# A change to a kernel

A Trainium2 kernel in raw Bass. Each change is traced through the code before it is run; then its result is given, and at the end why.

## The inputs

From the reference program:

~~~python
kernel_name = 'mk_adj_resnorm_d4_adj_64_3a7f29'
~~~

The reference program's inputs, by name, type and shape:

~~~text
x: float32 [3327, 64]
adj: float32 [3327, 3327]
L0_gnn_W: float32 [2, 128, 64]
L1_gnn_t: float32 [1]
L2_gnn_weight: float32 [64, 64]
L2_gnn_bias: float32 [64]
L3_gnn_W: float32 [64, 64]
L3_gnn_Theta: float32 [64, 64]
L3_gnn_Wq: float32 [64, 64]
L3_gnn_bq: float32 [64]
L3_gnn_Wv: float32 [64, 64]
L3_gnn_bv: float32 [64]
~~~

## The kernel

This version passes the check below. Parts that the changes do not touch are left out, as marked.

~~~python
from contextlib import ExitStack
import concourse.bass as bass
import numpy as np
from concourse import mybir
F32 = mybir.dt.float32
BF16 = mybir.dt.bfloat16
I16 = mybir.dt.int16
I8 = mybir.dt.int8
ALU = mybir.AluOpType
ACT = mybir.ActivationFunctionType
X = mybir.AxisListType.X
RMAX = bass.bass_isa.ReduceOp.max
RADD = bass.bass_isa.ReduceOp.add
N = 3327
D = 64
P = 128
NB = (N + P - 1) // P
NP = NB * P
HALF = NP // 2
HB = NB // 2
RING = 4
EARLY_RING = 8
BANK = 512
# ... lines 24 to 31 stand in the diff
HUGE = 1e30
NEIGHBOURS = 100
DECAY_SHIFT = 27
MARK = 1 << 14
THETA0, THETA_MAX, LAM = 0.000244, 0.0003, 0.1
EARLY_WEIGHTS = ["w0_agg", "w0_self", "w1_agg", "w1_self", "decay_w"]
# ... lines 38 to 41 left out
BASE = {}
_n = 0
for _name, _count in PASSES:
    BASE[_name] = _n
# ... lines 46 to 48 left out
DESCENDING = {"hop1"}
AGGS = ["hop0", "hop1", "ode", "decay", "edge0", "down0", "up0", "edge1", "down1", "up1"]
PRODUCTS = ["att0", "cos0", "att1", "cos1"]
# ... lines 52 to 63 left out
def steps_of(name):
    return 3 * RING if name.startswith("att") else RING
def piece_place(name, k, c):
    if name.startswith("att"):
        return (4 * k + c) % 3, 3
    return ((0, 2), (1, 2), (2, 5), (0, 3))[c] if k % 2 == 0 else ((1, 3), (2, 3), (0, 3), (1, 3))[c]
# ... lines 70 to 72 left out
def build_program(nc, adj, adj_t, x_nodes, x_feat, early_weights, late_weights, rows, bq, consts, decay_consts, x_kept, out):
    ctx = ExitStack()
    with ctx:
        def sb(name, cols, dt):
            return ctx.enter_context(nc.sbuf_tensor(name, [P, cols], dt))
        def sem(name):
            return ctx.enter_context(nc.semaphore(name))
# ... lines 80 to 83 left out
        pairs = sb("pairs", 2 * NP, F32)
        prod = [pairs[:, i * NP:(i + 1) * NP] for i in range(2)]
        agg_f = pairs[:, 0:HALF]
# ... lines 87 to 96 stand in the diff
            off[0] += words
            return a
# ... lines 99 to 128 stand in the diff
        decay_bias, value_bias, query_bias = rowt[:, 0:D], rowt[:, D:2 * D], rowt[:, 2 * D:2 * D + 1]
        cst = sb("cst", 2 * P + 2 * NB, F32)
        ident, twice = cst[:, 0:P], cst[:, P:2 * P]
        real, not_real = cst[:, 2 * P:2 * P + NB], cst[:, 2 * P + NB:2 * P + 2 * NB]
        ident_b = sb("ident_b", P, BF16)
        zeros_b = sb("zeros_b", P, BF16)
        ones_b = sb("ones_b", BANK, BF16)
# ... lines 136 to 138 left out
        small = {n: sb(n, NB, F32) for n in
                 ("mean", "var", "structural", "colsum", "imp", "comp", "blocked", "norm", "rnorm",
                  "conn", "node_z", "node_e", "dv", "edeg")}
        tiny = {n: sb(n, 1, F32) for n in ("pmax", "gmax", "ngmax", "psum_", "gsum", "thr", "query_shift")}
# ... lines 143 to 149 left out
        ps = ctx.enter_context(nc.psum_tensor("ps", [P, 8 * BANK], F32))
        def bank(b, cols=BANK, at=0):
            return ps[:, b * BANK + at:b * BANK + at + cols]
        def by_half(t):
# ... lines 154 to 171 stand in the diff
        early_loaded = [sem(f"early_loaded{i}") for i in range(EARLY_RING)]
        block_done = sem("block_done")
        stat_ready = sem("stat_ready")
        const_loaded = sem("const_loaded")
        consts_made = sem("consts_made")
        consts_cast = sem("consts_cast")
        evac_act = sem("evac_act")
        evac_dve = sem("evac_dve")
# ... lines 180 to 198 left out
        kept_read = sem("kept_read")
        proj_psum = sem("proj_psum")
        proj_read = sem("proj_read")
# ... lines 202 to 223 stand in the diff
        exp_done = sem("exp_done")
        rz_done = sem("rz_done")
        rz_ready = sem("rz_ready")
        row_cut = sem("row_cut")
        pruned = sem("pruned")
# ... lines 229 to 249 left out
        block = ctx.enter_context(nc.Block())
# ... lines 251 to 270 left out
        def slot_of(name, k):
            return place_of(name, k)[0]
        @block.sync
        def _(sp):
            sp.dma_start(xw[:, :], x_nodes).then_inc(const_loaded, 16)
            sp.dma_start(xt, x_feat).then_inc(const_loaded, 16)
            sp.dma_start(cst[:, :], consts).then_inc(const_loaded, 16)
            sp.dma_start(early_wt, early_weights).then_inc(const_loaded, 16)
# ... lines 279 to 285 stand in the diff
                def load(k, i):
                    n = BASE[name] + k
                    row = i * (-ring * P) + (NB - 1 - k) * P if down_rows else i * (ring * P) + k * P
                    row = row if isinstance(row, int) else sp.snap(row)
                    used = n + 1 + EARLY_RING - ring
                    sp.wait_ge(block_done, EARLY_RING + EARLY if name == "edge0" and k < 2 else i * ring + used)
                    slot, loaded, _ = place_of(name, k)
                    if quarter is None:
                        src, dst = source[bass.ds(row, P), :], slot[:, :]
                    else:
                        src = source[bass.ds(row, P), :].rearrange("p (h n) -> p h n", h=2)
# ... lines 297 to 313 left out
            for it in range(2):
# ... lines 315 to 323 left out
                if it == 1:
                    sp.wait_ge(down_ready, 2)
                    sp.dma_start(xw[:, :], x_kept).then_inc(kept, 16)
                stream(f"up{it}", adj_t)
            sp.wait_ge(out_ready, 1)
            sp.dma_start(out, blocks3(cur[:, :])[:, :, :]).then_inc(stored, 16)
            sp.wait_ge(stored, 16)
        @block.gpsimd
        def _(pool):
            pool.memset(zeros_b[:, :], 0.0).then_inc(consts_made, 1)
            pool.memset(ones_b[:, :], 1.0).then_inc(consts_made, 1)
# ... lines 335 to 345 stand in the diff
                    pool.wait_ge(block_done, i * ring + (BASE[name] + k + EARLY_RING - 1))
                    at = i * (-ring * D) + (NB - 1 - k) * D if name in DESCENDING else i * (ring * D) + k * D
                    pool.tensor_copy(stat[:, k % 2 * D:(k % 2 + 1) * D], source[:, bass.ds(at, D)])\
                        .then_inc(stat_ready, 1)
                each_block(pool, copy, ring)
            def feed_decay(q):
                def copy(k, i):
                    pool.wait_ge(decay_used, i * EARLY_RING + (q * NB + k + 3))
                    at = i * (-EARLY_RING * 3 * D) + (NB - 1 - k) * 3 * D
                    pool.tensor_copy(stat3[k % 2], support3[:, bass.ds(at, 3 * D)]).then_inc(stat_ready, 1)
# ... lines 356 to 370 left out
            pool.wait_ge(support_ready, 1)
            feed_decay(0)
            feed_decay(1)
# ... lines 374 to 390 stand in the diff
                feed(f"down{it}", cur)
                pool.wait_ge(up_ready, it + 1)
                feed(f"up{it}", cur)
        @block.tensor
        def _(pe):
            pe.sem_inc(block_done, EARLY_RING)
            pe.sem_inc(piece_read, 5)
# ... lines 398 to 405 left out
            def mm(o, l, r, start=True, stop=True):
                return pe.matmul(o, l, r, start=start, stop=stop, skip_group_check=True)
            def aggregate(name, pruned_base=None, between=None):
                ring = ring_of(name)
                def step(k, i):
                    if pruned_base is None:
                        slot = landed(pe, name, k, i)
                    else:
                        slot = slot_of(name, k)
                        pe.wait_ge(pruned, i * ring + (pruned_base + k + 1))
                    pe.wait_ge(stat_ready, i * ring + (stats_before[name] + k + 1))
                    s = stat[:, k % 2 * D:(k % 2 + 1) * D]
                    for o, w in HALF_CHUNKS:
                        for h in range(2):
                            last = mm(ps[h * D:(h + 1) * D, o:o + w], s, slot[:, h * HALF + o:h * HALF + o + w],
                                      start=k == 0)
                    last.then_inc(block_done, 1)
# ... lines 423 to 429 stand in the diff
                with pe.Fori(0, (NB - first) // ring) as i:
                    for k in range(first, first + ring):
                        step(k, i)
            def fold(e, right, first=4, also=None):
                pe.wait_ge(evac_act, e + 1)
                pe.wait_ge(evac_dve, e + 1)
                return to_nodes(agg_f, right, first, also)
            def to_nodes(left, right, first, also=None):
                for b in range(HB):
                    o = ps[:, first * BANK + b * P:first * BANK + (b + 1) * P]
                    last = mm(o, left[:, b * P:(b + 1) * P], right, stop=also is None)
                    if also is not None:
                        last = mm(o, xt[:, b * P:(b + 1) * P], also, start=False)
                return last
            def to_features(source, first):
                for b in range(HB):
                    for h in range(2):
                        last = mm(ps[h * D:(h + 1) * D, first * BANK + b * P:first * BANK + (b + 1) * P],
                                  source[:, (h * HB + b) * D:(h * HB + b + 1) * D], ident)
                return last
            def on_both_partition_halves(left, right, h, first):
# ... lines 451 to 462 stand in the diff
            aggregate("hop0")
            fold(0, W["w0_agg"], also=W["w0_self"]).then_inc(folded, 1)
            features_round(1)
# ... lines 466 to 475 left out
            for q in range(2):
# ... lines 477 to 490 left out
                def step(k, i, last_block=False, q=q, marks=marks, own_bits=own_bits):
# ... lines 492 to 507 left out
                    last.then_inc(decay_used, 1)
# ... lines 509 to 514 left out
                with pe.Fori(0, NB // EARLY_RING) as i:
                    for k in range(EARLY_RING):
                        step(k, i)
# ... lines 518 to 524 stand in the diff
                sums = name.startswith("att")
                for b in (6, 7):
# ... lines 527 to 542 stand in the diff
                        pe.wait_ge(rz_ready, i * steps + (g // 2 * NB + k + 1))
                        moving, s = prod[k % 2], rz32[:, k % 2 * 32:(k % 2 + 1) * 32]
                    else:
                        pe.wait_ge(pruned, i * RING + (g // 2 * 2 * NB + k + 1))
                        moving, s = slot_of(name, k), ones32[:, :]
                    for c, (o, w) in enumerate(ROW_CHUNKS):
                        r = c % 4
                        w = min(w, N - o)
                        last = mm(ps[32 * r:32 * r + 32, (6 + c // 4) * BANK:(6 + c // 4) * BANK + w], s,
                                  moving[:, o:o + w], start=False)
                    last.then_inc(product_free if sums else block_done, 1)
                    return last
                for k in range(2):
                    for c in range(4):
                        piece(k, 0, c)
                if sums:
                    with pe.Fori(0, NB // steps) as i:
                        for k in range(2, 2 + steps):
                            piece(k, i, 0)
                            columns(k - 2, i)
                            piece(k, i, 1)
                            piece(k, i, 2)
                            piece(k, i, 3)
                else:
                    def block(k, i, last_block=False):
                        piece(k, i, 3)
                        if not last_block:
                            piece(k + 1, i, 0)
                            piece(k + 1, i, 1)
                        columns(k - 2, i)
                        if not last_block:
                            piece(k + 1, i, 2)
                    for c in range(3):
                        piece(2, 0, c)
                    with pe.Fori(0, NB // RING - 1) as i:
                        for k in range(2, 2 + RING):
                            block(k, i)
# ... lines 580 to 592 stand in the diff
                                        ident)
                last.then_inc(colsum_t, 1)
            for it in range(2):
# ... lines 596 to 600 left out
                def between(k, it=it):
                    if k == 1:
                        on_both_partition_halves(W["query_w"], xt, 0, 4).then_inc(query_half, 1)
                    elif k == 5:
                        pe.wait_ge(query_f32, 2 * it + 1)
                        on_both_partition_halves(W["query_w"], xt, 1, 4).then_inc(query_half, 1)
# ... lines 607 to 645 stand in the diff
                pe.wait_ge(up_ready, it + 1)
                def turn(k, i, c, it=it):
                    o, w = HALF_CHUNKS[c]
                    if c == 0:
                        pe.wait_ge(col_ready, i * RING + (it * NB + k + 1))
                    pe.wait_ge(up_pruned, i * (4 * RING) + (4 * (it * NB + k) + c + 1))
                    for h in range(2):
                        for t in range(0, w, P):
                            last = mm(bank(4 + 2 * (c % 2) + h, P, t),
# ... lines 655 to 679 left out
        def _(act):
            def evac(n_done, e):
                act.wait_ge(block_done, EARLY_RING + n_done)
                act.activation(agg_f[:, 0:2 * BANK], ps[:, 0:2 * BANK], ACT.Copy).then_inc(evac_act, 1)
# ... lines 684 to 709 left out
            for q in range(2):
                def relu(k, i, q=q):
                    act.wait_ge(decay_used, i * EARLY_RING + (q * NB + k + 3))
                    for c, (o, w) in enumerate(QUART_CHUNKS):
                        act.wait_ge(tri_done, i * (4 * EARLY_RING) + (4 * (q * NB + k) + 2 * c + 1))
                        dst = decay[k % 2].bitcast(I16)[:, o:o + w]
                        act.activation(dst, bank(c, w), ACT.Relu).then_inc(relu_act, 1)
                each_block(act, relu, EARLY_RING)
# ... lines 718 to 745 stand in the diff
                                   accum_out=rowsum[:, k % 2:k % 2 + 1]).then_inc(exp_done, 1)
                each_block(act, lambda k, i: exps(k, i, 2 * it))
                def node_exp(r):
# ... lines 749 to 767 stand in the diff
                    act.wait_ge(row_cut, i * RING + (it * NB + k + 1))
# ... lines 769 to 775 stand in the diff
                root(small["dv"][:, :], small["node_z"][:, :], deg_sq, it + 1, deg_rt)
                evac(BASE[f"up{it}"], 5 + 3 * it)
                act.wait_ge(down_ready, it + 1)
                def columns(k, i):
                    act.wait_ge(signs_t, i * (4 * RING) + (4 * (it * NB + k) + 4))
                    at = i * (RING * P) + k * P
                    dst = sign_cols[k % 2].rearrange("p (b n) -> p b n", b=NB)
                    act.activation(dst, signs3[:, :, bass.ds(at, P)], ACT.Copy).then_inc(col_ready, 1)
# ... lines 784 to 788 left out
        def _(dve):
            links = [0]
            def link(ins):
                links[0] += 1
                ins.then_inc(dve_chain, 1)
                dve.wait_ge(dve_chain, links[0])
            def evac(n_done, cols=HALF - 2 * BANK):
                dve.wait_ge(block_done, EARLY_RING + n_done)
                dve.tensor_copy(agg_f[:, 2 * BANK:HALF], ps[:, 2 * BANK:HALF]).then_inc(evac_dve, 1)
# ... lines 798 to 801 left out
            def layernorm():
# ... lines 803 to 806 left out
                for h in range(2):
                    b = slice(h * HB, (h + 1) * HB)
                    dve.tensor_tensor(s[:, b], s[:, b], per_node(mean[:, :])[:, b], ALU.subtract).then_inc(centred, 1)
                for h in range(2):
                    b = slice(h * HB, (h + 1) * HB)
                    dve.wait_ge(squared, 2 * lns[0] + h + 1)
                    last = dve.tensor_reduce(mean[:, b], q[:, b], axis=X, op=ALU.add)
                link(last)
                dve.tensor_scalar(mean[:, :], mean[:, :], 1.0 / D, None, ALU.mult).then_inc(ln_var, 1)
                lns[0] += 1
                dve.wait_ge(ln_sd, lns[0])
                link(dve.reciprocal(small["var"][:, :], small["var"][:, :]))
# ... lines 819 to 826 stand in the diff
            dve.wait_ge(tanh_done, 1)
            link(dve.tensor_tensor(scr_a, scr_a, xw[:, :], ALU.add))
# ... lines 829 to 872 left out
            dve.tensor_copy(agg_f[:, QUART:HALF], bank(6, QUART)).then_inc(evac_dve, 1)
            dve.wait_ge(folded, 4)
            dve.wait_ge(biased, 1)
            link(dve.tensor_tensor(by_half(scr_a), node_psum(0), by_half(scr_b), ALU.add))
# ... lines 877 to 892 stand in the diff
                    landed(dve, name, k, i * (steps // RING))
# ... lines 894 to 905 stand in the diff
                g, steps = PRODUCTS.index(name), steps_of(name)
                dve.wait_ge(piece_read, i * (4 * steps) + ((g * NB + k) * 4 + 4 + 5))
                one = slice(k % 2, k % 2 + 1)
                dve.tensor_reduce(negmax[:, one], max4[:, 4 * (k % 2):4 * (k % 2) + 4], axis=X, op=ALU.max, negate=True)\
                    .then_inc(negmax_ready, 1)
                if name.startswith("att"):
                    dve.memset(gates[:, 8 + k % 2:9 + k % 2], 0.0).then_inc(block_done, 1)
# ... lines 913 to 916 left out
                def block(k, i):
                    product_piece(name, k, i, 0)
                    if finish is not None:
                        scale(k - 1, i)
                    product_piece(name, k, i, 1)
                    if finish is None:
                        scale(k - 1, i)
                    product_piece(name, k, i, 2)
                    product_piece(name, k, i, 3)
                    product_max(name, k, i)
                    if finish is not None:
                        finish(k - 1, i)
# ... lines 929 to 939 left out
            def column_sums(g, dst):
                dve.wait_ge(colsum_t, g + 1)
                for h, rows_, cols, at in ((0, (0, 4), 3, 0), (1, (0, 2), 3, 12), (1, (2, 4), 4, 18)):
                    v = bank(6 + h).rearrange("p (s r z) -> p r s z", r=4, z=32)[:, rows_[0]:rows_[1], 0:cols, 0]
                    o = dst[:, at:at + (rows_[1] - rows_[0]) * cols].rearrange("p (r s) -> p r s", s=cols)
                    last = dve.tensor_copy(o, v)
                return last
            def node_softmax(r, threshold, dst):
                dve.tensor_reduce(tiny["pmax"][:, :], small["node_z"][:, :], axis=X, op=ALU.max).then_inc(part_max, 1)
                dve.wait_ge(all_max, r + 1)
                dve.tensor_scalar(tiny["ngmax"][:, :], tiny["gmax"][:, :], -1.0, None, ALU.mult).then_inc(soft_bias, 1)
                dve.wait_ge(all_sum, r + 1)
                link(dve.tensor_scalar(tiny["thr"][:, :], tiny["gsum"][:, :], threshold, None, ALU.mult))
                link(dve.tensor_scalar(dst, small["node_e"][:, :], tiny["thr"][:, :], None, ALU.is_ge))
            for it in range(2):
# ... lines 955 to 961 stand in the diff
                dve.tensor_copy(by_half(xw[:, :]), node_psum(4)).then_inc(proj_read, 1)
                dve.wait_ge(proj_read, it + 1)
                link(dve.tensor_tensor(scr_b, xw[:, :], xw[:, :], ALU.mult))
                link(dve.tensor_reduce(S["imp"], blocks3(scr_b), axis=X, op=ALU.add))
                dve.tensor_scalar(S["imp"], S["imp"], 1e-16, None, ALU.max).then_inc(struct_sq, 1)
# ... lines 967 to 980 stand in the diff
                    dve.wait_ge(rz_done, i * steps + (it * NB + k + 1))
# ... lines 982 to 993 stand in the diff
                link(dve.tensor_scalar(S["imp"], S["structural"], 0.5, None, ALU.mult))
                link(dve.scalar_tensor_tensor(out=S["imp"], in0=S["colsum"], scalar=0.5 / N, in1=S["imp"],
                                              op0=ALU.mult, op1=ALU.add))
                link(dve.tensor_tensor(S["imp"], S["imp"], real, ALU.mult))
# ... lines 998 to 1020 stand in the diff
                    at = bass.ds(i * RING + k, 1)
                    dve.scalar_tensor_tensor(out=cut[:, one], in0=rowsum[:, one], scalar=th_edge,
                                             in1=S["blocked"][:, at], op0=ALU.mult, op1=ALU.add).then_inc(row_cut, 1)
                def prune(k, i):
                    one = slice(k % 2, k % 2 + 1)
                    at = bass.ds(i * RING + k, 1)
                    slot = slot_of(f"cos{it}", k)
                    dve.wait_ge(row_cut, i * RING + (it * NB + k + 1))
# ... lines 1029 to 1086 left out
def kernel(x, adj, L0_gnn_W, L1_gnn_t, L2_gnn_weight, L2_gnn_bias, L3_gnn_W, L3_gnn_Theta, L3_gnn_Wq, L3_gnn_bq,
# ... lines 1088 to 1092 left out
    def nodes(a):
        return np.ascontiguousarray(a.reshape(NB, P, -1).transpose(1, 0, 2).reshape(P, -1))
    x, adj = f(x), f(adj)
    xp = np.zeros((NP, D), np.float32)
# ... lines 1097 to 1102 stand in the diff
        t = np.zeros((P, P), np.float32)
        t[:D, :D] = t[D:, D:] = m
        return t
    early = np.concatenate([twice_diagonal(m) for m in
                            (w0[0, :D], w0[0, D:], w0[1, :D], w0[1, D:], f(L2_gnn_weight))], 1)
    late = np.concatenate([twice_diagonal(m) for m in (f(L3_gnn_W), f(L3_gnn_Theta), f(L3_gnn_Wv))]
                          + [np.tile(f(L3_gnn_Wq), (2, 2))], 1)
# ... lines 1110 to 1112 left out
    twice = np.tile(np.eye(D, dtype=np.float32), (2, 2))
    real = np.ones((P, NB), np.float32)
    real[N - (NB - 1) * P:, NB - 1] = 0
    consts = np.concatenate([eye, twice, real, np.where(real > 0, 0, -HUGE).astype(np.float32)], 1)
# ... lines 1117 to 1123 stand in the diff
    args = [nc.dram_tensor(n, a.shape, F32, kind="ExternalInput").ap() for n, a in arrays.items()]
    kept = nc.dram_tensor("x_kept", (P, NB * D), F32, kind="Internal").ap()
    out = nc.dram_tensor("out", (P, NB, D), F32, kind="ExternalOutput").ap()
# ... lines 1127 to 1130 left out
~~~

## The check

Each version is built for the chip and then run in the instruction-level simulator with its race detector on. The run must end, and the outputs must be finite and agree with the reference within bounds. A version can fail by a data race, a semaphore race, a deadlock, NaN or inf, wrong values, a read of memory that it has not written, or a refusal by the build. The simulator fills memory that was never written with NaN and refuses most reads of bytes that still belong to an earlier tile.

## Change 1, to the kernel above

~~~diff
--- before.py
+++ after.py
@@ -24,8 +24,7 @@
 HALF_CHUNKS = [(o, min(BANK, HALF - o)) for o in range(0, HALF, BANK)]
 QUART = HALF // 2
 QUART_CHUNKS = [(o, min(BANK, QUART - o)) for o in range(0, QUART, BANK)]
-PIECE = NP // 4
-PIECES = [(o, min(PIECE, NP - o)) for o in range(0, NP, PIECE)]
+PIECE = HALF // 4
 ROW_CHUNKS = [(3 * P * c, 3 * P) for c in range(6)] + [(18 * P, 4 * P), (22 * P, 4 * P)]
 LO, HI = slice(0, D), slice(D, P)
 LN_EPS = 1e-5
@@ -87,10 +86,9 @@
         col_rows = pairs[:, HALF:HALF + 2 * BANK]
         xw = sb("xw", NB * D, F32)
         cur = sb("cur", NB * D, F32)
-        right12 = sb("right12", NP, BF16)
-        right21 = sb("right21", NP, BF16)
-        right31 = sb("right31", NP, BF16)
-        cos13 = cur[:, :].bitcast(BF16)
+        hats = sb("hats", NP + HALF, F32)
+        hat_left, hat_right = hats[:, 0:NP], hats[:, NP:NP + HALF]
+        early_b, late_b, decay_b = (hats[:, i * HALF:(i + 1) * HALF].bitcast(BF16) for i in range(3))
         off = [0]
         def work(words):
             a = arena[:, off[0]:off[0] + words]
@@ -99,30 +97,22 @@
         xt = work(HALF)
         scr_a = work(NB * D)
         scr_b = work(NB * D)
-        full = work(NP)
-        rest = work(NP)
-        part1 = work(NP // 2).bitcast(BF16)
-        part2 = work(NP // 2).bitcast(BF16)
-        part3 = work(NP // 2).bitcast(BF16)
-        query12 = work(NP // 2).bitcast(BF16)
-        query13 = work(NP // 2).bitcast(BF16)
+        query = work(NP)
+        edge_right = work(HALF)
+        diagonals = work(HALF).bitcast(BF16)
         assert off[0] <= NB * NP // 4
         early_slots = slots + [arena[:, NB * NP // 4 - i * NP:NB * NP // 4 - (i - 1) * NP]
                                for i in range(1, EARLY_RING - RING + 1)]
-        hat12, hat21 = (full[:, i * NP // 2:(i + 1) * NP // 2].bitcast(BF16) for i in range(2))
-        hat31, hat13 = (rest[:, i * NP // 2:(i + 1) * NP // 2].bitcast(BF16) for i in range(2))
-        diagonals = part1
-        mask_row = part2
-        support3 = full.bitcast(BF16)[:, 0:NB * 3 * D]
+        support3 = query.bitcast(BF16)[:, 0:NB * 3 * D]
         nbr = [pairs[:, HALF + i * QUART:HALF + (i + 1) * QUART].bitcast(BF16) for i in range(4)]
         decay = [pairs[:, HALF + (4 + i) * QUART:HALF + (5 + i) * QUART] for i in range(2)]
-        tri = right31[:, 0:P]
-        rest_tri = right31[:, P:2 * P]
-        start_bits = right31[:, 2 * P:3 * P]
-        stat3 = [right31[:, (3 + 2 * i) * P:(3 + 2 * i) * P + 3 * D] for i in range(2)]
-        sign_cols = [right12[:, :], right21[:, :]]
+        tri = decay_b[:, 0:P]
+        rest_tri = decay_b[:, P:2 * P]
+        start_bits = decay_b[:, 2 * P:3 * P]
+        stat3 = [decay_b[:, (3 + 2 * i) * P:(3 + 2 * i) * P + 3 * D] for i in range(2)]
+        sign_cols = [early_b, late_b]
         wt = sb("wt", len(LATE_WEIGHTS) * P, F32)
-        early_wt = right12[:, :].bitcast(F32)[:, 0:len(EARLY_WEIGHTS) * P]
+        early_wt = hats[:, 0:len(EARLY_WEIGHTS) * P]
         W = {n: t[:, i * P:(i + 1) * P] for names, t in ((EARLY_WEIGHTS, early_wt), (LATE_WEIGHTS, wt))
              for i, n in enumerate(names)}
         rowt = sb("rowt", 2 * D + 1, F32)
@@ -154,18 +144,16 @@
             return t.rearrange("p (h b d) -> p h b d", h=2, d=D)
         def node_psum(first):
             return ps[:, first * BANK:first * BANK + NB * D].rearrange("p (b h d) -> p h b d", h=2, d=D)
-        def halves_psum():
-            return ps[:, :].rearrange("p (h n) -> p h n", h=2)[:, :, 0:HALF]
-        def two(t):
-            return t.rearrange("p (h n) -> p h n", h=2)
         def per_node(t):
             return t.unsqueeze(2).to_broadcast([P, NB, D])
         def per_node4(t):
             return t.rearrange("p (h b) -> p h b", h=2).unsqueeze(3).to_broadcast([P, 2, HB, D])
         def per_feature4(t):
             return t.unsqueeze(1).unsqueeze(1).to_broadcast([P, 2, HB, D])
-        def stacked(t):
-            return t.rearrange("p (b c d) -> p b c d", c=2, d=D)
+        def pieces3(t, c):
+            return t[:, 0:NP].rearrange("p (h n) -> p h n", h=2)[:, :, c * PIECE:(c + 1) * PIECE]
+        def pieces_psum(buf):
+            return ps[:, 2 * buf * BANK:2 * (buf + 1) * BANK].rearrange("p (h n) -> p h n", h=2)[:, :, 0:PIECE]
         def blocks3(t):
             return t.rearrange("p (b d) -> p b d", d=D)
         slot_loaded = [sem(f"slot_loaded{i}") for i in range(RING)]
@@ -202,22 +190,15 @@
         struct_sq = sem("struct_sq")
         struct_done = sem("struct_done")
         query_f32 = sem("query_f32")
-        parts = sem("parts")
-        cut_act = sem("cut_act")
-        stack_act = sem("stack_act")
-        cut_ready = sem("cut_ready")
-        pool_chain = sem("pool_chain")
-        hat_parts = sem("hat_parts")
-        turned = sem("turned")
-        turned_dve = sem("turned_dve")
-        turned_act = sem("turned_act")
+        shift_ready = sem("shift_ready")
+        hat_ready = sem("hat_ready")
+        hat_psum = sem("hat_psum")
+        hat_copied = sem("hat_copied")
         diagonal_ready = sem("diagonal_ready")
         mask_psum = sem("mask_psum")
-        mask_ready = sem("mask_ready")
         right_ready = sem("right_ready")
         query_half = sem("query_half")
         value_psum = sem("value_psum")
-        dup_psum = sem("dup_psum")
         piece_ready = sem("piece_ready")
         piece_read = sem("piece_read")
         negmax_ready = sem("negmax_ready")
@@ -279,7 +260,7 @@
             sp.dma_start(wt[:, :], late_weights).then_inc(const_loaded, 16)
             sp.dma_start(rowt[:, 0:2 * D], rows).then_inc(const_loaded, 16)
             sp.dma_start(rowt[:, 2 * D:2 * D + 1], bq).then_inc(const_loaded, 16)
-            sp.dma_start(full[:, 0:2 * P], decay_consts).then_inc(const_loaded, 16)
+            sp.dma_start(query[:, 0:2 * P], decay_consts).then_inc(const_loaded, 16)
             def stream(name, source, quarter=None):
                 ring = ring_of(name)
                 down_rows = quarter is not None or name in DESCENDING
@@ -335,11 +316,6 @@
             pool.memset(ones32[:, :], 1.0).then_inc(consts_made, 1)
             pool.memset(start_bits, -float(MARK - NEIGHBOURS * P) / P).then_inc(consts_made, 1)
             pool.memset(eps_t[:, :], LN_EPS).then_inc(consts_made, 1)
-            steps = [0]
-            def linked(ins):
-                steps[0] += 1
-                ins.then_inc(pool_chain, 1)
-                pool.wait_ge(pool_chain, steps[0])
             def feed(name, source):
                 ring = ring_of(name)
                 def copy(k, i):
@@ -374,17 +350,6 @@
             for it in range(2):
                 pool.wait_ge(value_ready, it + 1)
                 feed(f"edge{it}", scr_a)
-                pool.wait_ge(cut_ready, 2 * it + 2)
-                hat = blocks3(scr_a)
-                p1, p2, p3 = stacked(hat12)[:, :, 0], stacked(hat12)[:, :, 1], stacked(hat31)[:, :, 0]
-                linked(pool.tensor_tensor(hat, blocks3(cur[:, :]), per_node(small["rnorm"][:, :]), ALU.mult))
-                linked(pool.tensor_copy(p1, hat))
-                linked(pool.tensor_tensor(hat, hat, p1, ALU.subtract))
-                linked(pool.tensor_copy(p2, hat))
-                linked(pool.tensor_tensor(p3, hat, p2, ALU.subtract))
-                for dst, part, src in ((hat21, 0, p2), (hat21, 1, p1), (hat31, 1, p1), (hat13, 0, p1), (hat13, 1, p3)):
-                    last = pool.tensor_copy(stacked(dst)[:, :, part], src)
-                last.then_inc(hat_parts, 1)
                 node_softmax(2 * it)
                 node_softmax(2 * it + 1)
                 pool.wait_ge(down_ready, it + 1)
@@ -423,7 +388,7 @@
                 if between is None:
                     each_block(pe, step, ring)
                     return
-                first = 10
+                first = 22
                 for k in range(first):
                     step(k, 0)
                     between(k)
@@ -451,12 +416,6 @@
                 for o, w in HALF_CHUNKS:
                     last = mm(bank(first, w, o), left[h * D:(h + 1) * D, :], right[h * D:(h + 1) * D, o:o + w])
                 return last
-            def to_stack(source, half, first):
-                dst = ps[:, first * BANK:(first + 2) * BANK].bitcast(BF16)
-                for b in range(HB):
-                    at = (half * HB + b) * P
-                    last = pe.transpose(dst[:, b * P:(b + 1) * P], source[:, at:at + P], ident_b[:, :])
-                last.then_inc(turned, 1)
             def features_round(r):
                 pe.wait_ge(x_ready, r)
                 to_features(cur[:, :], 0).then_inc(xt_psum, 1)
@@ -518,7 +477,7 @@
                 step(NB - 2, 0)
                 step(NB - 1, 0, last_block=True)
             fold(3, ident, first=0).then_inc(folded, 1)
-            def product(name, left12, left13, before_sums=None, after_sums=None):
+            def product(name, left, right):
                 it = PRODUCTS.index(name) // 2
                 steps = steps_of(name)
                 g = PRODUCTS.index(name)
@@ -527,16 +486,13 @@
                     mm(bank(b), zeros_b[:, :], ones_b[:, :])
                 def piece(k, i, c):
                     at = i * (steps * P) + k * P
-                    o, w = PIECES[c]
                     buf, ago = piece_place(name, k, c)
                     if not sums and k == 0:
                         pe.wait_ge(right_ready, 2 * it + c // 2 + 1)
                     pe.wait_ge(piece_read, i * (steps * 4) + ((g * NB + k) * 4 + c + 1 - ago + 5))
-                    for n, (left, right) in enumerate(((left12, right12), (left12, right21), (left13, right31))):
-                        for s in range(0, w, BANK):
-                            v = min(BANK, w - s)
-                            last = mm(bank(2 * buf, v, s), left[:, bass.ds(at, P)], right[:, o + s:o + s + v],
-                                      start=n == 0)
+                    for h, side in enumerate((LO, HI)):
+                        last = mm(bank(2 * buf + h, PIECE), left[side, bass.ds(at, P)],
+                                  right[side, c * PIECE:(c + 1) * PIECE])
                     last.then_inc(piece_ready, 1)
                 def columns(k, i):
                     if sums:
@@ -580,13 +536,9 @@
                     for k in range(NB - RING, NB):
                         block(k, 0, last_block=k == NB - 1)
                 columns(NB - 2, 0)
-                if before_sums is not None:
-                    pe.wait_ge(piece_read, (g + 1) * NB * 4 + 5)
-                    before_sums()
                 columns(NB - 1, 0)
+                pe.wait_ge(piece_read, (g + 1) * NB * 4 + 5)
                 mm(bank(5, 1), zeros_b[:, :], ones_b[:, 0:1]).then_inc(colsum_psum, 1)
-                if after_sums is not None:
-                    after_sums()
                 pe.wait_ge(colsum_sbuf, g + 1)
                 for t in range(8):
                     last = pe.transpose(ps[:, 6 * BANK + t * P:6 * BANK + (t + 1) * P], col_rows[:, t * P:(t + 1) * P],
@@ -607,39 +559,28 @@
                     elif k == 9:
                         pe.wait_ge(query_f32, 2 * it + 2)
                         to_nodes(xt, W["hyper_w"], 4).then_inc(proj_psum, 1)
+                    elif k == 13:
+                        pe.wait_ge(proj_read, it + 1)
+                        pe.wait_ge(hat_ready, it + 1)
+                        to_features(scr_b, 4).then_inc(hat_psum, 1)
+                    elif k == 16:
+                        pe.wait_ge(hat_copied, 3 * it + 1)
+                        on_both_partition_halves(twice, hat_right, 0, 4).then_inc(hat_psum, 1)
+                    elif k == 19:
+                        pe.wait_ge(hat_copied, 3 * it + 2)
+                        on_both_partition_halves(twice, hat_right, 1, 4).then_inc(hat_psum, 1)
                 aggregate(f"edge{it}", between=between)
                 pe.wait_ge(evac_act, 5 + 3 * it)
                 pe.wait_ge(evac_dve, 5 + 3 * it)
-                pe.wait_ge(proj_read, it + 1)
+                pe.wait_ge(hat_copied, 3 * it + 3)
+                product(f"att{it}", query, edge_right)
+                pe.wait_ge(diagonal_ready, it + 1)
                 for h in range(2):
-                    last = on_both_partition_halves(twice, agg_f, h, 4 * h)
-                last.then_inc(dup_psum, 1)
-                pe.wait_ge(cut_ready, 2 * it + 2)
-                def first_stack(it=it):
-                    pe.wait_ge(hat_parts, it + 1)
-                    to_stack(hat12, 0, 0)
-                    to_stack(hat12, 1, 2)
-                def second_stack(it=it):
-                    to_stack(hat21, 0, 4)
-                    pe.wait_ge(turned_dve, 4 * it + 1)
-                    to_stack(hat21, 1, 0)
-                product(f"att{it}", query12, query13, first_stack, second_stack)
-                pe.wait_ge(turned_dve, 4 * it + 2)
-                to_stack(hat31, 0, 2)
-                pe.wait_ge(turned_act, 4 * it + 1)
-                to_stack(hat31, 1, 4)
-                pe.wait_ge(turned_act, 4 * it + 2)
-                to_stack(hat13, 0, 0)
-                pe.wait_ge(turned_act, 4 * it + 3)
-                to_stack(hat13, 1, 2)
-                for h, (first, taken, n) in enumerate(((4, turned_act, 4), (0, turned_dve, 4))):
-                    pe.wait_ge(diagonal_ready, 2 * it + h + 1)
-                    pe.wait_ge(taken, 4 * it + n)
                     for o, w in HALF_CHUNKS:
-                        last = mm(bank(first, w, o), ones_b[:, 0:P], diagonals[:, h * HALF + o:h * HALF + o + w])
-                    last.then_inc(mask_psum, 1)
-                pe.wait_ge(mask_ready, 2 * it + 2)
-                product(f"cos{it}", right12, cos13)
+                        last = mm(ps[h * D:(h + 1) * D, o:o + w], ones_b[:, 0:D],
+                                  diagonals[:, h * HALF + o:h * HALF + o + w])
+                last.then_inc(mask_psum, 1)
+                product(f"cos{it}", hat_left, hat_right)
                 aggregate(f"down{it}", pruned_base=(2 * it + 1) * NB)
                 fold(5 + 3 * it, ident).then_inc(folded, 1)
                 name = f"up{it}"
@@ -718,28 +659,20 @@
             act.wait_ge(decay_used, 4 + 2 * NB)
             act.activation(agg_f[:, 0:QUART], bank(4, QUART), ACT.Copy).then_inc(evac_act, 1)
             layernorm_root()
-            def first_parts(n, stacks):
-                act.wait_ge(cut_act, n)
-                for dst, side in stacks:
-                    last = act.activation(dst[side, :], part1[side, :], ACT.Copy)
-                last.then_inc(stack_act, 1)
             for it in range(2):
                 features(2 + it)
-                act.wait_ge(parts, it + 1)
+                act.wait_ge(shift_ready, it + 1)
                 for h in range(2):
                     act.wait_ge(query_half, 2 * it + h + 1)
-                    act.activation(full[:, h * HALF:(h + 1) * HALF], bank(4, HALF), ACT.Identity,
+                    act.activation(query[:, h * HALF:(h + 1) * HALF], bank(4, HALF), ACT.Identity,
                                    bias=tiny["query_shift"][:, :], scale=D ** -0.5).then_inc(query_f32, 1)
-                act.wait_ge(query_f32, 2 * it + 2)
-                act.activation(part1, full, ACT.Copy).then_inc(cut_act, 1)
-                first_parts(2 * it + 1, ((query12, LO), (query13, LO)))
                 root(small["structural"][:, :], small["imp"][:, :], struct_sq, it + 1, struct_done)
                 root(small["norm"][:, :], small["rnorm"][:, :], norm_sq, it + 1, norm_rt)
-                evac(BASE[f"att{it}"], 4 + 3 * it)
-                act.wait_ge(dup_psum, it + 1)
-                act.wait_ge(cut_ready, 2 * it + 1)
-                act.activation(two(part1), halves_psum(), ACT.Copy).then_inc(cut_act, 1)
-                first_parts(2 * it + 2, ((right12, LO), (right21, HI), (right31, HI)))
+                for n, dst in enumerate((hat_right, hat_left[:, 0:HALF], hat_left[:, HALF:NP])):
+                    act.wait_ge(hat_psum, 3 * it + n + 1)
+                    act.activation(dst, bank(4, HALF), ACT.Copy).then_inc(hat_copied, 1)
+                act.wait_ge(block_done, EARLY_RING + BASE[f"att{it}"])
+                act.activation(edge_right[:, 0:2 * BANK], ps[:, 0:2 * BANK], ACT.Copy).then_inc(evac_act, 1)
                 def exps(k, i, g):
                     act.wait_ge(negmax_ready, i * RING + (g * NB + k + 1))
                     act.activation(prod[k % 2][:, 0:N], prod[k % 2][:, 0:N], ACT.Exp, bias=negmax[:, k % 2:k % 2 + 1],
@@ -749,19 +682,7 @@
                     act.wait_ge(soft_bias, r + 1)
                     act.activation(small["node_e"][:, :], small["node_z"][:, :], ACT.Exp, bias=tiny["ngmax"][:, :],
                                    accum_out=tiny["psum_"][:, :]).then_inc(part_sum, 1)
-                def take(dst, h, first, n):
-                    act.wait_ge(turned, 8 * it + n)
-                    act.activation(dst[:, h * HALF:(h + 1) * HALF], ps[:, first * BANK:(first + 2) * BANK].bitcast(BF16)
-                                   [:, 0:HALF], ACT.Copy).then_inc(turned_act, 1)
-                take(right21, 0, 4, 3)
-                take(right21, 1, 0, 4)
-                take(right31, 0, 2, 5)
                 node_exp(2 * it)
-                take(right31, 1, 4, 6)
-                for h in range(2):
-                    act.wait_ge(mask_psum, 2 * it + h + 1)
-                    act.activation(mask_row[:, h * HALF:(h + 1) * HALF], bank(4 - 4 * h, HALF), ACT.Copy)\
-                        .then_inc(mask_ready, 1)
                 def exp_and_sign(k, i):
                     g = 2 * it + 1
                     exps(k, i, g)
@@ -769,7 +690,6 @@
                     at = i * (RING * NP) + k * NP
                     act.activation(signs[:, bass.ds(at, N)], prod[k % 2][:, 0:N], ACT.Sign,
                                    bias=cut[:, k % 2:k % 2 + 1], scale=-1.0).then_inc(product_free, 1)
-                act.wait_ge(turned, 8 * it + 8)
                 act.wait_ge(right_ready, 2 * it + 2)
                 each_block(act, exp_and_sign)
                 node_exp(2 * it + 1)
@@ -819,8 +739,8 @@
                 return dve.tensor_tensor(blocks3(cur[:, :]), s, per_node(small["var"][:, :]), ALU.mult)
             dve.wait_ge(const_loaded, 8 * 16)
             dve.tensor_copy(ident_b[:, :], ident).then_inc(consts_cast, 1)
-            dve.tensor_copy(tri, full[:, 0:P]).then_inc(consts_cast, 1)
-            dve.tensor_copy(rest_tri, full[:, P:2 * P]).then_inc(consts_cast, 1)
+            dve.tensor_copy(tri, query[:, 0:P]).then_inc(consts_cast, 1)
+            dve.tensor_copy(rest_tri, query[:, P:2 * P]).then_inc(consts_cast, 1)
             evac(BASE["hop1"])
             features(0)
             evac(BASE["ode"])
@@ -877,16 +797,6 @@
             link(layernorm())
             dve.tensor_scalar(cur[:, (NB - 1) * D:NB * D], cur[:, (NB - 1) * D:NB * D], real[:, NB - 1:NB], None,
                               ALU.mult).then_inc(x_ready, 1)
-            def cut_parts(source, as_halves, stacks, n):
-                dve.wait_ge(cut_act, n)
-                shape = two if as_halves else (lambda t: t)
-                link(dve.tensor_tensor(shape(rest), source, shape(part1), ALU.subtract))
-                link(dve.tensor_copy(part2, rest))
-                link(dve.tensor_tensor(part3, rest, part2, ALU.subtract))
-                dve.wait_ge(stack_act, n)
-                for dst, side, src in stacks:
-                    last = dve.tensor_copy(dst[side, :], src[side, :])
-                last.then_inc(cut_ready, 1)
             def product_piece(name, k, i, c):
                 g, steps = PRODUCTS.index(name), steps_of(name)
                 if c == 0:
@@ -894,12 +804,10 @@
                     dve.wait_ge(product_free, i * steps + (g * NB + k + 1))
                     if name.startswith("cos") and k >= 2:
                         dve.wait_ge(pruned, i * steps + ((g - 1) * NB + k - 1))
-                o, w = PIECES[c]
-                w = min(w, N - o)
                 dve.wait_ge(piece_ready, i * (4 * steps) + ((g * NB + k) * 4 + c + 1))
                 dve.memset(gates[:, 4 * (k % 2) + c:4 * (k % 2) + c + 1], 0.0)
-                dve.tensor_tensor_reduce(out=prod[k % 2][:, o:o + w], in0=bank(2 * piece_place(name, k, c)[0], w),
-                                         in1=slot_of(name, k)[:, o:o + w], scale=1.0, scalar=-3.0e38, op0=ALU.mult,
+                dve.tensor_tensor_reduce(out=pieces3(prod[k % 2], c), in0=pieces_psum(piece_place(name, k, c)[0]),
+                                         in1=pieces3(slot_of(name, k), c), scale=1.0, scalar=-3.0e38, op0=ALU.mult,
                                          op1=ALU.max, accum_out=max4[:, 4 * (k % 2) + c:4 * (k % 2) + c + 1])\
                     .then_inc(piece_read, 1)
             def product_max(name, k, i):
@@ -955,7 +863,7 @@
                 th_comp, th_edge, th_node = thresholds(it)
                 S = {n: t[:, :] for n, t in small.items()}
                 features(2 + it)
-                dve.tensor_scalar(tiny["query_shift"][:, :], query_bias, D ** -0.5, None, ALU.mult).then_inc(parts, 1)
+                dve.tensor_scalar(tiny["query_shift"][:, :], query_bias, D ** -0.5, None, ALU.mult).then_inc(shift_ready, 1)
                 dve.wait_ge(value_psum, it + 1)
                 dve.tensor_tensor(by_half(scr_a), node_psum(0), per_feature4(value_bias), ALU.add).then_inc(value_ready, 1)
                 dve.wait_ge(proj_psum, it + 1)
@@ -967,14 +875,13 @@
                 link(dve.tensor_tensor(scr_b, cur[:, :], cur[:, :], ALU.mult))
                 link(dve.tensor_reduce(S["rnorm"], blocks3(scr_b), axis=X, op=ALU.add))
                 dve.tensor_scalar(S["rnorm"], S["rnorm"], 1e-16, None, ALU.max).then_inc(norm_sq, 1)
-                cut_parts(full, False, ((query12, HI, part2), (query13, HI, part3)), 2 * it + 1)
                 dve.wait_ge(norm_rt, it + 1)
                 link(dve.tensor_scalar(S["rnorm"], S["norm"], 1e-8, None, ALU.max))
                 link(dve.reciprocal(S["rnorm"], S["rnorm"]))
-                evac(BASE[f"att{it}"])
-                dve.wait_ge(dup_psum, it + 1)
-                cut_parts(halves_psum(), True, ((right12, HI, part2), (right21, LO, part2), (right31, LO, part3)),
-                          2 * it + 2)
+                dve.tensor_tensor(blocks3(scr_b), blocks3(cur[:, :]), per_node(S["rnorm"]), ALU.mult)\
+                    .then_inc(hat_ready, 1)
+                dve.wait_ge(block_done, EARLY_RING + BASE[f"att{it}"])
+                dve.tensor_copy(edge_right[:, 2 * BANK:HALF], ps[:, 2 * BANK:HALF]).then_inc(evac_dve, 1)
                 def weigh(k, i, steps=steps_of(f"att{it}")):
                     dve.wait_ge(exp_done, i * steps + (2 * it * NB + k + 1))
                     dve.reciprocal(row_rz[:, k % 2:k % 2 + 1], rowsum[:, k % 2:k % 2 + 1]).then_inc(rz_done, 1)
@@ -982,12 +889,6 @@
                     dve.tensor_scalar(rz32[:, k % 2 * 32:(k % 2 + 1) * 32], ones32[:, :], row_rz[:, k % 2:k % 2 + 1],
                                       real[:, bass.ds(i * steps + k, 1)], ALU.mult, ALU.mult).then_inc(rz_ready, 1)
                 product_pass(f"att{it}", weigh)
-                def take(dst, h, first, n):
-                    dve.wait_ge(turned, 8 * it + n)
-                    dve.tensor_copy(dst[:, h * HALF:(h + 1) * HALF],
-                                    ps[:, first * BANK:(first + 2) * BANK].bitcast(BF16)[:, 0:HALF]).then_inc(turned_dve, 1)
-                take(right12, 0, 0, 1)
-                take(right12, 1, 2, 2)
                 column_rows(2 * it)
                 link(column_sums(2 * it, S["colsum"]))
                 dve.wait_ge(struct_done, it + 1)
@@ -998,23 +899,17 @@
                 link(dve.tensor_tensor(S["node_z"], S["imp"], not_real, ALU.add))
                 node_softmax(2 * it, th_comp, S["comp"])
                 link(dve.tensor_scalar(S["blocked"], S["comp"], -HUGE, HUGE, ALU.mult, ALU.add))
-                for h in range(2):
-                    nodes_ = diagonals[:, h * HALF:(h + 1) * HALF].rearrange("p (b n) -> p b n", n=P)
-                    dve.tensor_tensor(nodes_, ident_b[:, :].unsqueeze(1).to_broadcast([P, HB, P]),
-                                      S["comp"][:, h * HB:(h + 1) * HB].unsqueeze(2).to_broadcast([P, HB, P]), ALU.mult)\
-                        .then_inc(diagonal_ready, 1)
+                dve.tensor_tensor(diagonals.rearrange("p (b n) -> p b n", n=P),
+                                  ident_b[:, :].unsqueeze(1).to_broadcast([P, NB, P]),
+                                  S["comp"].unsqueeze(2).to_broadcast([P, NB, P]), ALU.mult).then_inc(diagonal_ready, 1)
+                dve.wait_ge(mask_psum, it + 1)
+                part = slice(0, 2 * PIECE)
+                dve.tensor_tensor(hat_right[:, part], ps[:, part], hat_right[:, part], ALU.mult).then_inc(right_ready, 1)
+                part = slice(2 * PIECE, HALF)
+                link(dve.tensor_tensor(hat_right[:, part], ps[:, part], hat_right[:, part], ALU.mult))
+                dve.tensor_copy(hat_right[HI, HALF - 1:HALF], hat_right[HI, HALF - 2:HALF - 1]).then_inc(right_ready, 1)
                 if it == 0:
                     dve.wait_ge(kept_read, 1)
-                take(cos13, 0, 0, 7)
-                take(cos13, 1, 2, 8)
-                dve.wait_ge(turned_act, 4 * it + 4)
-                dve.wait_ge(turned_dve, 4 * it + 4)
-                for h in range(2):
-                    dve.wait_ge(mask_ready, 2 * it + h + 1)
-                    part = slice(h * HALF, (h + 1) * HALF)
-                    for stack in (right12, right21, right31):
-                        last = dve.tensor_tensor(stack[:, part], stack[:, part], mask_row[:, part], ALU.mult)
-                    last.then_inc(right_ready, 1)
                 def cut_of(k, i):
                     dve.wait_ge(exp_done, i * RING + ((2 * it + 1) * NB + k + 1))
                     one = slice(k % 2, k % 2 + 1)
@@ -1097,6 +992,8 @@
     xp[:N] = x
     ap = np.zeros((NP, NP), np.float32)
     ap[:N, :N] = adj
+    ap_t = np.ascontiguousarray(ap.T)
+    ap[:N, N] = adj[:, N - 1]
     x_feat = np.ascontiguousarray(xp.T.reshape(D, 2, HALF).transpose(1, 0, 2).reshape(P, HALF))
     w0 = f(L0_gnn_W)
     def twice_diagonal(m):
@@ -1117,7 +1014,7 @@
     later = np.tri(P, P, -1, dtype=np.float32)
     tri = -P * later + MARK * eye
     decay_consts = np.concatenate([tri, -P - tri], 1)
-    arrays = {"adj": ap, "adj_t": np.ascontiguousarray(ap.T), "x_nodes": nodes(xp), "x_feat": x_feat,
+    arrays = {"adj": ap, "adj_t": ap_t, "x_nodes": nodes(xp), "x_feat": x_feat,
               "early_weights": early, "late_weights": late, "rows": rows, "bq": bq, "consts": consts, "decay_consts": decay_consts}
     arrays = {n: np.ascontiguousarray(a) for n, a in arrays.items()}
     nc = bacc.Bacc("TRN2", target_bir_lowering=False, num_devices=1)
~~~

### Trace

1. Diff in order.
 - PIECE drops from NP//4 to HALF//4 = 416, and PIECES goes.
 - Three right stacks become `hats` [P, 4992] F32, viewed as hat_left, hat_right and early_b/late_b/decay_b.
 - The arena now holds xt, scr_a, scr_b, query, edge_right, diagonals.
 - New views pieces3 and pieces_psum. New semaphores shift_ready, hat_ready, hat_psum, hat_copied; many others go.
 - Pool loses its hat arithmetic.
 - PE: `first` goes from 10 to 22, to_stack goes, product takes fp32 left/right, between() gains k = 13, 16, 19, and the mask goes to PSUM only.
 - ACT: copies banks 4-7 into the hats and evacuates into edge_right.
 - DVE: a piece is [P, 2, 416], the hat comes from DVE, and the mask is multiplied straight from PSUM.
 - Host: ap column N repeats column N-1; adj_t is taken before that.

2. Sizes. N = 3327, NB = 26, NP = 3328, HALF = 1664, HB = 13. `hats` is 4992*4 = 19968 bytes a partition; the three removed tiles were 3*3328*2 = 19968. No growth. early_wt, tri and stat3 keep their old relative bytes.

3. Arena offsets in words: xt 0, scr_a 1664, scr_b 3328, query 4992-8320, edge_right to 9984, diagonals to 11648. The arena is 21632 words, and its four early slots begin at 21632-13312 = 8320. Do support3 or the decay constants in query touch a streamed slot? query ends exactly at 8320, so no. edge_right and diagonals do overlap early slots, but they are first written after edge0, which PE aggregates after the decay pass.

4. Aggregate with first = 22: `Fori(0, (NB - first) // ring)` = 4 // 4 = 1 trip, k = 22..25. All 26 blocks are covered, and the between calls run after steps 0..21.

5. Hat chain, it = 0. Could it deadlock? PE at k = 13 waits proj_read 1 and hat_ready 1. DVE gives proj_read after proj_psum (PE, k = 9), then needs struct_sq/norm_sq roots from ACT, which come after both query copies. ACT then waits hat_psum 1. No link needs a PE step beyond 13, so it advances. At k = 16 PE waits hat_copied 1 before reusing banks 4-7, at k = 19 hat_copied 2, and product waits hat_copied 3. Aggregation uses banks 0-3 only. The order is closed by those waits.

6. scr_b: the square is linked, and the reduce reading it is linked too, before hat_ready's instruction writes scr_b. `per_node(S["rnorm"])` is read after `link(dve.reciprocal(...))`. Sound.

7. Geometry of product. left[side] and right[side] both start at partition 0 or 64; query and hat_left repeat the 64 features on both halves (query_w is tiled 2x2, and `twice` copies). right holds node half h on partition half h. Output goes to bank 2*buf+h, 416 columns, under 512. The two row tiles use different banks. pieces3 maps (h, c) to columns h*1664 + c*416, matching. The DVE reduce has one PSUM input.

8. Padding column 3327 now enters the maximum. For att, does it change the max? ap[:N, N] = adj[:, N-1], so if the edge pass streams adj, edge_right's last column equals that of node 3326 and the product is a duplicate. The source line of the edge stream is left out. For cos, `dve.tensor_copy(hat_right[HI, HALF - 1:HALF], hat_right[HI, HALF - 2:HALF - 1])` makes the same duplicate. exps reads 0:N only. Row N of ap and of ap_t stays zero, so a nonzero padding node feeds nobody.

9. End of att0: PE waits piece_read (g+1)*104+5 = 109 before `mm(bank(5, 1), ...)`, so every buffer in banks 0-5 has been read. The mask then goes into banks 0-3: column tiles 0 and 64, after diagonal_ready 1. One increment per it for diagonal_ready and mask_psum; waits agree.

10. Mask consumers. DVE waits mask_psum, then runs:
 - op A: `hat_right[:, part]`, part = 0:832, reading ps[:, 0:832], increment right_ready to 1;
 - op B: part = 832:1664, reading ps[:, 832:1664], that is bank 1 from its column 320, bank 2, and bank 3 up to column 128;
 - then the padding copy, right_ready to 2.
 Question: does PE leave banks 1-3 alone until op B has read them?

11. PE's next work is product cos0, g = 1. It clears banks 6 and 7, then piece(0, 0, 0): `pe.wait_ge(right_ready, 2 * it + c // 2 + 1)` = 1. Next, piece_read >= (26+0)*4 + 0 + 1 - 2 + 5 = 108, with 109 already reached. piece_place("cos0", 0, 0) gives buf 0. It writes bank 0 columns 0-415 and bank 1 columns 0-415, the latter being ps columns 512-927.

12. Op B reads ps columns 832-1663. Columns 832-927 on all 128 partitions are written by piece 0 and read by op B. Op B's completion shows only in right_ready 2 (through the link and the copy), and piece 0 waited for 1. Nothing else on PE between mask_psum and piece 0 waits on DVE.

13. piece(0, 0, 1): c // 2 = 0, so right_ready 1 again; piece_read threshold 104+1+1-2+5 = 109, reached. Buf 1 is banks 2 and 3: columns 1024-1439 and 1536-1951, all overlapping op B's range except its tail. Again unordered. piece(0, 0, 2) waits for right_ready 2, too late. The old code copied the mask to SBUF mask_row first, and PE waited `mask_ready` 2*it+2 before cos; that wait left with the removed block.

14. Does queue order save it? DVE runs op B after op A, but PE is a separate engine released by op A's increment. The Trainium skill's PSUM page says engines must be kept apart per bank and quadrant by a semaphore, since the hardware does not arbitrate a TensorE write against a VectorE read. Here both the bank and the bytes coincide, in time as well, since op B is 832 elements long and PE is released just as it begins.

15. Other places: cos left = hat_left is not rewritten until sign_cols in the up pass. diagonals and signs share the arena, but ACT waits right_ready 2*it+2 before the first Sign, and the mask matmuls precede that. cur is no longer overwritten by cos13. No fault found there.

16. Weighing. Everything through att0 appears ordered. At the start of cos0 the wait on the half-done right_ready covers the SBUF operand hat_right but not the PSUM mask that op B still reads. It holds on every schedule as an unordered pair, and wrong masks would only be its consequence. The forecast is a data race on PSUM banks 1-3.

Verdict before the run: it fails with a data race (chance of passing: 5 in 100).

### Result

The version was refused by the build.

~~~text
AssertionError: a register-held lhsT / LDWEIGHTS address is not supported with float32 operands
  line 576, in _: product(f"att{it}", query, edge_right)
  line 517, in product: piece(k, i, 0)
  line 494, in piece: last = mm(bank(2 * buf + h, PIECE), left[side, bass.ds(at, P)],
  line 372, in mm: return pe.matmul(o, l, r, start=start, stop=stop, skip_group_check=True)
~~~

## Trying a fix

The message says that a float32 stationary operand cannot have a register-held address. Its line 494 is the new matmul in `piece`, whose operand is `left[side, bass.ds(at, P)]`; line 517 calls it from the `att` loop. There `at = i * (steps * P) + k * P` holds the `Fori` register. The change made `left` float32 where the stacks were BF16. The `cos` loop passes the same `at`, so it has the same slip. A repair must give build-time addresses. Python loops on PE do so with the same order and counts: 2 trips of 12 blocks, and 5 trips of 4. Staging copies would need new buffers and semaphores. The second slip is steps 12 and 13: `cos` piece 0 waits for one `right_ready` only, while DVE still reads the mask.

~~~diff
--- before.py
+++ after.py
@@ -489,5 +489,5 @@
                     buf, ago = piece_place(name, k, c)
                     if not sums and k == 0:
-                        pe.wait_ge(right_ready, 2 * it + c // 2 + 1)
+                        pe.wait_ge(right_ready, 2 * it + 2)
                     pe.wait_ge(piece_read, i * (steps * 4) + ((g * NB + k) * 4 + c + 1 - ago + 5))
                     for h, side in enumerate((LO, HI)):
@@ -513,5 +513,5 @@
                         piece(k, 0, c)
                 if sums:
-                    with pe.Fori(0, NB // steps) as i:
+                    for i in range(NB // steps):
                         for k in range(2, 2 + steps):
                             piece(k, i, 0)
@@ -531,5 +531,5 @@
                     for c in range(3):
                         piece(2, 0, c)
-                    with pe.Fori(0, NB // RING - 1) as i:
+                    for i in range(NB // RING - 1):
                         for k in range(2, 2 + RING):
                             block(k, i)
~~~

With integer `i`, every stationary slice in both products is fixed, and the semaphore thresholds, buffers and ring slots stay the same. The `right_ready` wait now covers both mask multiplications and the padding copy, none of which waits for a `cos` piece, so it adds no cycle. No memory is added; only the PE program grows. The ACT and DVE code of the change has not yet been built, and the padding column rests partly on left-out lines, so some risk remains. Chance of passing: 77 in 100.

The patched version passed the check.

The pass confirms that build-time addresses in both products remove the refusal and that no other refusal is left in the patched version. The patch cures the fault for the check; the patched version was not run on a chip. It keeps the float32 products and gives up the two PE loops, and with the `right_ready` edit the start of `cos` pieces 0 and 1 beside the second mask multiply. No run tested that edit alone. The try said that a repair must give build-time addresses. That does not hold for a repair that goes back to the BF16 stacks: with them, read on all 128 partitions, the register-held address was accepted before the change.

## Why change 1 failed

The rule comes from the message: the build takes a float32 stationary operand only at an address known when the program is built. Before the change the same register-held slice served BF16 stacks, and that dtype protected it. The prologue calls `piece(k, 0, c)` with a plain 0, so it passes.

The wait has its own rule: a PE write to a PSUM bank must be ordered after every earlier read of that bank by another engine in the quadrants that PE writes. At the start of `cos` only the `right_ready` count gives that order against the mask reads on DVE.

On a chip. The build refuses this version, so no program exists and nothing reaches a chip.

The trace in hindsight. Step 7 stopped short. It checked the start partitions of `left[side]` and `right[side]`, the banks and the width, but not the column address `bass.ds(at, P)` together with the new F32 dtype. Step 1 noted "product takes fp32 left/right", and no step tested what that does to the weight operand under `pe.Fori`.

The race of steps 10 to 14 agrees with the printed lines, but the failing version was never run, so no run showed it. The forecast of a data race in step 16 and in the verdict was false as to the result: the build refused the version before any run.

The patched version does not have that race: all four pieces of `cos` block 0 wait for both increments of `right_ready`.

To carry over. When a change makes a matmul's stationary operand float32, or puts the slice of a float32 one under a loop register, check whether its address is held in a register; this build refuses a register-held `lhsT` address with float32 operands, while constant addresses pass.
